# A change to a kernel

A Trainium2 kernel in raw Bass. Each change is traced through the code before it is run; then its result is given, and at the end why.

## The inputs

From the reference program:

~~~python
kernel_name = 'mk_adj_ffn_d1_adj_r2_3ca6a2'
_drawn_inputs = setup_inputs
def setup_inputs(seed: int=0):
    np.random.seed(seed)
    _w = jnp.asarray
    def _rec_inputs():
        import jax
        import jax.numpy as jnp
        _gk = jax.random.key(seed)
        x = -0.0002928 + 1 * jax.random.normal(jax.random.fold_in(_gk, 1), (128, 128, 128), jnp.float32)
        _a = jax.random.bernoulli(jax.random.fold_in(_gk, 2), 0.125, (128, 128))
        adj = _a.astype(jnp.int32)
        return (x, adj)
    x, adj = _rec_inputs()
    def _L0_gnn_setup():
        import jax, jax.numpy as jnp
        import numpy as np
        LEAKY_ALPHA = 0.2
        key = jax.random.key(seed)
        k1, k2, k3, k4 = jax.random.split(key, 4)
        B, N, Fin, Fout = (8, 1024, 128, 128)
        h = jax.random.normal(k1, (B, N, Fin), dtype=jnp.float32)
        adj = jax.random.randint(k2, (N, N), 0, 2, dtype=jnp.int32)
        W = jax.random.normal(k3, (Fin, Fout), dtype=jnp.float32) * (1.414 * (6.0 / (Fin + Fout)) ** 0.5)
        a = jax.random.normal(k4, (2 * Fout, 1), dtype=jnp.float32) * (1.414 * (6.0 / (2 * Fout + 1)) ** 0.5)
        return {'h': h, 'adj': adj, 'W': W, 'a': a}
    _L0_gnn_all = _L0_gnn_setup()
    _L0_gnn_in = {k: v for k, v in _L0_gnn_all.items() if k in ('W', 'a')}
    del _L0_gnn_all
    def _L0_ffn_setup():
        import jax, jax.numpy as jnp
        import numpy as np
        TOP_K = 2
        LN_EPS = 1e-05
        key = jax.random.key(seed)
        ks = jax.random.split(key, 8)
        B, S, D, E, H = (16, 512, 128, 8, 512)
        x = jax.random.normal(ks[0], (B, S, D), dtype=jnp.float32)
        Wr = jax.random.normal(ks[1], (D, E), dtype=jnp.float32) * 0.1
        br = jnp.zeros((E,), dtype=jnp.float32)
        ln_g = jnp.ones((E, D), dtype=jnp.float32)
        ln_b = jnp.zeros((E, D), dtype=jnp.float32)
        W1 = jax.random.normal(ks[2], (E, D, H), dtype=jnp.float32) * (1.0 / np.sqrt(D))
        b1 = jnp.zeros((E, H), dtype=jnp.float32)
        W2 = jax.random.normal(ks[3], (E, H, D), dtype=jnp.float32) * (1.0 / np.sqrt(H))
        b2 = jnp.zeros((E, D), dtype=jnp.float32)
        return {'x': x, 'Wr': Wr, 'br': br, 'ln_g': ln_g, 'ln_b': ln_b, 'W1': W1, 'b1': b1, 'W2': W2, 'b2': b2}
    _L0_ffn_all = _L0_ffn_setup()
    _L0_ffn_in = {k: v for k, v in _L0_ffn_all.items() if k in ('Wr', 'br', 'ln_g', 'ln_b', 'W1', 'b1', 'W2', 'b2')}
    del _L0_ffn_all
    return {'x': x, 'adj': adj, 'L0_gnn_W': _L0_gnn_in['W'], 'L0_gnn_a': _L0_gnn_in['a'], 'L0_ffn_Wr': _L0_ffn_in['Wr'], 'L0_ffn_br': _L0_ffn_in['br'], 'L0_ffn_ln_g': _L0_ffn_in['ln_g'], 'L0_ffn_ln_b': _L0_ffn_in['ln_b'], 'L0_ffn_W1': _L0_ffn_in['W1'], 'L0_ffn_b1': _L0_ffn_in['b1'], 'L0_ffn_W2': _L0_ffn_in['W2'], 'L0_ffn_b2': _L0_ffn_in['b2']}
def setup_inputs(seed=0):
    import zlib
    import numpy as np
    out = dict(_drawn_inputs(seed))
    spreads = {'L0_ffn_br': (0.0, 0.1),
     'L0_ffn_ln_g': (1.0, 0.2),
     'L0_ffn_ln_b': (0.0, 0.286),
     'L0_ffn_b1': (0.0, 0.288),
     'L0_ffn_b2': (0.0, 0.1)}
    factors = {}
    for name, (base, spread) in spreads.items():
        noise = np.random.default_rng([zlib.crc32(name.encode()), seed]).standard_normal(out[name].shape)
        drawn = base * np.exp(spread * noise) if base else spread * noise
        out[name] = jnp.asarray(drawn.astype(out[name].dtype))
    for name, factor in factors.items():
        out[name] = (out[name] * factor).astype(out[name].dtype)
    return out
~~~

## The kernel

This version passes the check below. Parts that the changes do not touch are left out, as marked.

~~~python
import concourse.bass as bass
from concourse import mybir
from contextlib import ExitStack
F32 = mybir.dt.float32
F16 = mybir.dt.float16
BF16 = mybir.dt.bfloat16
I32 = mybir.dt.int32
ALU = mybir.AluOpType
ACT = mybir.ActivationFunctionType
AXX = mybir.AxisListType.X
B, N, D = 128, 128, 128
E, H = 8, 512
HC = H // 128
GB = 4
NG = B // GB
CB = 8
BLK = 4 * GB
PAIRS = 2 * B * N
TP = 256
# ... lines 20 to 28 stand in the diff
def program(nc, x, adj, W, a, Wr, br, ln_g, ln_b, W1, b1, W2, b2, out):
    ctx = ExitStack()
    with ctx:
        def sb(name, shape, dt=F32):
            return ctx.enter_context(nc.sbuf_tensor(name, shape, dt))
        def sem(name):
            return ctx.enter_context(nc.semaphore(name))
        rows_d = nc.dram_tensor("rows_d", [E * CAP + TP, ROW], I32).ap()
        y_d = nc.dram_tensor("y_d", [PAIRS, D], F32).ap()
        ps = ctx.enter_context(nc.psum_tensor("ps", [128, 8, 512], F32))
        def bank(n):
            return ps[:, n, :].rearrange("p (b d) -> p b d", b=GB)
        ps_hT, ps_wh, ps_s, ps_pT, ps_att, ps_xT = (bank(n) for n in range(6))
        ps_l = ps[:, 6, 0:GB * E].rearrange("p (b e) -> p b e", e=E)
        ps_r = ps[:, 7, 0:BLK * E].rearrange("p (b e) -> p b e", e=E)
        ident = sb("ident", [128, 128])
        ident16 = sb("ident16", [128, 128], F16)
# ... lines 46 to 59 stand in the diff
        ident_b = sb("ident_b", [128, 128], BF16)
        w_gnn = sb("w_gnn", [128, 128])
        w_gnnT = sb("w_gnnT", [128, 128])
# ... lines 63 to 83 left out
        xhl = sb("xhl", [128, 4, GB, 2 * D], F16)
        st1 = sb("st1", [128, 2, GB, 6])
        mv1 = sb("mv1", [128, 2, GB, 2])
        nbias1 = sb("nbias1", [128, 2, GB])
        h = sb("h", [128, 2, GB, D])
        hT = sb("hT", [128, 2, GB, 128])
        wh = sb("wh", [128, 2, GB, D])
        e_sc = sb("e_sc", [128, 2, GB, 128])
# ... lines 92 to 95 left out
        pT = sb("pT", [128, 2, GB, 128])
        hp = sb("hp", [128, 2, GB, D])
        ex = sb("ex", [128, 2, GB, D])
# ... lines 99 to 104 stand in the diff
        nbias2 = sb("nbias2", [128, 2, GB])
        unsc = sb("unsc", [128, 2, GB])
        xn = sb("xn", [128, 2, GB, D])
        xnT = sb("xnT", [128, 2, GB, 128])
        lg = sb("lg", [128, BLK, E])
# ... lines 110 to 113 left out
        pick = sb("pick", [128, 2, BLK])
# ... lines 115 to 118 left out
        seen = sb("seen", [128, E])
        seen_b = sb("seen_b", [128, E], BF16)
        gap = sb("gap", [128, BLK])
        egap = sb("egap", [128, BLK])
# ... lines 123 to 142 stand in the diff
        s_cols = sem("s_cols")
        s_wT_T = sem("s_wT_T")
        s_wT = sem("s_wT")
# ... lines 146 to 148 left out
        s_prep = sem("s_prep")
# ... lines 150 to 155 left out
        s_b2_moved = sem("s_b2_moved")
        s_x_in = sem("s_x_in")
        s_veps_set = sem("s_veps_set")
# ... lines 159 to 165 stand in the diff
        s_hT = sem("s_hT")
        s_wh_ps = sem("s_wh_ps")
        s_wh = sem("s_wh")
        s_s_ps = sem("s_s_ps")
        s_relu = sem("s_relu")
        s_leaky = sem("s_leaky")
        s_nmx = sem("s_nmx")
        s_p = sem("s_p")
        s_pT_ps = sem("s_pT_ps")
        s_pT = sem("s_pT")
        s_att_ps = sem("s_att_ps")
        s_rsm = sem("s_rsm")
        s_rtot = sem("s_rtot")
        s_hp = sem("s_hp")
# ... lines 180 to 185 left out
        s_vq = sem("s_vq")
# ... lines 187 to 192 left out
        s_l_ps = sem("s_l_ps")
        s_l = sem("s_l")
        s_route = sem("s_route")
        s_gap = sem("s_gap")
        s_egap = sem("s_egap")
# ... lines 198 to 205 stand in the diff
        s_pads = sem("s_pads")
        s_rT_ps = sem("s_rT_ps")
        s_rT = sem("s_rT")
# ... lines 209 to 213 left out
        s_yw = sem("s_yw")
# ... lines 215 to 217 left out
        s_scat = [sem(f"s_scat{n}") for n in range(2)]
        s_rows_in = [sem(f"s_rows_in{n}") for n in range(RB)]
        s_y_out = [sem(f"s_y_out{n}") for n in range(YB)]
        s_y_in = [sem(f"s_y_in{n}") for n in range(2)]
        def since(n, first):
            return not isinstance(n, int) or n >= first
        class Chain:
            def __init__(self, eng, sem, base, steps):
                self.eng, self.sem, self.base, self.steps, self.n = eng, sem, base, steps, 0
            def __call__(self, ins):
                self.n += 1
                ins.then_inc(self.sem, 1)
                self.eng.wait_ge(self.sem, self.base + self.n)
            def end(self):
                assert self.n == self.steps, self.n
        def group(g):
            return not isinstance(g, int) or 0 <= g < NG
        def of(g, b=None):
# ... lines 236 to 249 stand in the diff
            return k == 1 and not (isinstance(s, int) and s < 5)
        TURNS_B = (NT - 2 - 2) // RB
        def phase_b(eng, slot):
# ... lines 253 to 259 left out
        def tile(t):
            return not isinstance(t, int) or 0 <= t < NT
# ... lines 262 to 279 left out
        def _(sp):
# ... lines 281 to 310 left out
            sp.wait_ge(s_b2_parts, 2)
            sp.dma_start(b2_hl[0:1, :], b2_h[:, :]).then_inc(s_b2_moved, 16)
            sp.dma_start(b2_hl[1:2, :], b2_l[:, :]).then_inc(s_b2_moved, 16)
            with sp.Fori(4, B // CB) as i:
                load_x(i)
            sp.wait_ge(s_tab, 1)
            for q in range(2):
                sp.wait_ge(s_scat[q], 128 * (NG // 2))
# ... lines 319 to 325 left out
            sp.wait_ge(s_pads, 16 * (E + 1))
            def load_rows(t, k):
                r = sp.value_load(tabs[0:1, bass.ds(t, 1)], min_val=0, max_val=E * CAP)
                sp.dma_start(row_in[:, k, :, :], rows_d[bass.ds(r, TP), :].rearrange("(c p) r -> p c r", p=128))\
                    .then_inc(s_rows_in[k], 16)
            for k in range(RB):
# ... lines 332 to 339 stand in the diff
                sp.wait_ge(s_y_out[q], 32 * NT // YB)
            yv = y_d.rearrange("(b n k) d -> n b (k d)", n=N, k=2)
            ov = out.rearrange("b n d -> n b d")
            def load_y(c, q):
                sp.dma_start(y_in(q), yv[:, bass.ds(c * CB, CB), :]).then_inc(s_y_in[q], 16)
            def store(c):
                sp.wait_ge(s_c_sum, c + 1)
                v = bass.ds(c * CB, CB)
                sp.dma_start(ov[:, v, :], x1[:, v, :]).then_inc(s_stored, 16)
# ... lines 349 to 354 left out
            for q in range(2):
                store(B // CB - 2 + q)
            sp.wait_ge(s_stored, 16 * (B // CB))
# ... lines 358 to 394 stand in the diff
                    pool.wait_ge(s_yw, s + 1)
                    pool.nop(nofuse=True)
# ... lines 397 to 410 stand in the diff
                    act.activation(w1h[:, e * H:(e + 1) * H], w_stage[:, 0, :], ACT.Copy,
# ... lines 412 to 421 stand in the diff
                    for b in range(GB):
# ... lines 423 to 429 stand in the diff
                        act.wait_ge(s_hT_ps, g - 1)
# ... lines 431 to 437 stand in the diff
                    act.activation(egap[:, :], gap[:, :], ACT.Exp).then_inc(s_egap, 1)
                g, q = s + 1, (k + 1) % 2
                if group(g):
                    act.wait_ge(s_pT_ps, g + 1)
                    if since(g, 2):
                        act.wait_ge(s_att_ps, g - 1)
                    act.copy(pT[:, q, :, :], ps_pT).then_inc(s_pT, 1)
                g, q = s - 1, (k - 1) % 2
                if group(g):
# ... lines 447 to 450 left out
                    act.nop(nofuse=True)
                    for b in range(GB):
# ... lines 453 to 489 stand in the diff
                t, q = s + 2, k % 2
                if tile(t):
                    act.wait_ge(s_rT_ps, t + 1)
                    if since(t, 2):
                        act.wait_ge(s_up_ps, t - 1)
                    act.copy(rT[:, q, :], ps_rT(q)).then_inc(s_rT, 1)
                t, q = s + 1, (k + 1) % 2
                if tile(t):
# ... lines 498 to 501 left out
                    for c in range(HC):
                        last = act.activation(hid(q)[:, c, :], ps_up(q)[:, c, :], ACT.Gelu,
                                              bias=b1c[:, bass.ds(e * HC + c, 1)], scale=1.0 / WS)
                    last.then_inc(s_gelu, 1)
# ... lines 506 to 528 stand in the diff
            prep(dve.tensor_tensor(mask_bias[:, :], mask_bias[:, :], ident[:, :], ALU.max))
            prep(dve.tensor_scalar(mask_bias[:, :], mask_bias[:, :], 1.0, -NEG, ALU.subtract, ALU.mult))
# ... lines 531 to 533 left out
            dve.memset(veps[:, :, :], 1.0).then_inc(s_veps_set, 1)
            dve.tensor_scalar(b2_h[:, :], b2_f[:, :], WS, None, ALU.mult).then_inc(s_b2_parts, 1)
            dve.wait_ge(s_b2_parts, 1)
            dve.scalar_tensor_tensor(b2_l[:, :], b2_f[:, :], WS, b2_h[:, :], ALU.mult, ALU.subtract).then_inc(s_b2_parts, 1)
            dve.wait_ge(s_cols_T, 1)
            dve.tensor_copy(cols[:, 0:50], ps[:, 0, 0:50]).then_inc(s_cols, 1)
            dve.wait_ge(s_cols, 1)
            dve.tensor_scalar(g_ws[:, :], cols[:, 32:40], WS, None, ALU.mult).then_inc(s_cols, 1)
            dve.wait_ge(s_wT_T, 1)
            dve.tensor_copy(w_gnnT[:, :], ps[:, 1, 0:128]).then_inc(s_wT, 1)
            dve.wait_ge(s_wa_mm, 1)
            dve.tensor_copy(br_rep[:, :], ps[:, 2, 2:2 + E])
            dve.tensor_copy(wa[:, :], ps[:, 2, 0:2]).then_inc(s_wa, 1)
# ... lines 547 to 549 left out
            def stats(g, q, st, s_stats):
                dve.nop(nofuse=True)
                for b in range(GB):
                    last = dve.bn_stats(st[:, q, b, :], x1_of(g, b))
                last.then_inc(s_stats, 1)
            def mean_variance(g, q, st, mv, s_stats, s_aggr):
                dve.wait_ge(s_stats, g + 1)
                dve.nop(nofuse=True)
                for b in range(GB):
                    last = dve.bn_aggr(mv[:, q, b, :], st[:, q, b, :])
                last.then_inc(s_aggr, 1)
            ALLE = [128, BLK, E]
            def picks(j, c):
                dve.wait_ge(s_l, j * 4 + 4)
                c(dve.tensor_tensor(lg[:, :, :], lg[:, :, :], spread(br_rep[:, :], ALLE, 1), ALU.add))
                for src, top, oh, n in ((lg, top1, oh1, 0), (lg2, top2, oh2, 1)):
# ... lines 566 to 571 left out
                    if n == 0:
                        c(dve.scalar_tensor_tensor(lg2[:, :, :], oh1[:, :, :], -3e38, lg[:, :, :], ALU.mult, ALU.add))
                        dve.tensor_copy(seen_b[:, :], seen[:, :]).then_inc(s_seen, 1)
                dve.tensor_tensor(both[:, :, :], oh1[:, :, :], oh2[:, :, :], ALU.add).then_inc(s_both, 1)
                dve.tensor_tensor(gap[:, :], top2[:, :], top1[:, :], ALU.subtract).then_inc(s_gap, 1)
            def places(j, c, k, ids_of):
                dve.wait_ge(s_both, j + 1)
                c(dve.tensor_reduce(blk_sum[:, :], both[:, :, :].rearrange("p b e -> p e b"), AXX, ALU.add))
                dve.tensor_tensor(seen[:, :], seen[:, :], blk_sum[:, :], ALU.add)
# ... lines 581 to 590 stand in the diff
                c(dve.tensor_tensor(lg2[:, :, :], rk[:, :, :], oh2[:, :, :], ALU.mult))
                dve.tensor_reduce(pos[:, 0, :], eq[:, :, :], AXX, ALU.add)
                c(dve.tensor_reduce(pos[:, 1, :], lg2[:, :, :], AXX, ALU.add))
            def rows(g, q, k):
# ... lines 595 to 607 stand in the diff
                    dve.scalar_tensor_tensor(w1l[:, v], w_stage[:, 0, :], g_ws[:, e:e + 1], w1h[:, v],
                                             ALU.mult, ALU.subtract).then_inc(s_w_lo, 1)
                    dve.wait_ge(s_w_hi, 2 * e + 2)
                    dve.scalar_tensor_tensor(w2l[:, v], w_stage[:, 1, :], WS, w2h[:, v],
                                             ALU.mult, ALU.subtract).then_inc(s_w_lo, 1)
                    if e == E - 1:
                        dve.wait_ge(s_b1_mm, E)
                        dve.tensor_tensor(b1c[:, :], ps[:, 7, 0:E * HC], cols[:, 0:E * HC], ALU.add).then_inc(s_b1c, 1)
                q, q1 = k % 2, (k + 1) % 2
                if group(s):
                    dve.wait_ge(s_p, s + 1)
                    dve.reciprocal(rsm[:, q, :], sm[:, q, :]).then_inc(s_rsm, 1)
                if group(s + 1):
                    dve.wait_ge(s_relu, s + 2)
# ... lines 622 to 656 stand in the diff
                if group(s):
# ... lines 658 to 666 stand in the diff
                                             ALU.max, ALU.add).then_inc(s_x1, 1)
                    dve.wait_ge(s_x1, s + 1)
# ... lines 669 to 674 left out
                if group(s):
                    mean_variance(s, q, st2, mv2, s_stats2, s_aggr2)
# ... lines 677 to 683 stand in the diff
                    c = Chain(dve, s_vq_chain, s * 3, 3)
                    c(dve.tensor_scalar(veps[:, q, GB:2 * GB], mv2[:, q, :, 1], EPS, None, ALU.add))
# ... lines 686 to 688 left out
                    dve.tensor_scalar(veps[:, q, 2 * GB:], veps[:, q, 2 * GB:], EPS, None, ALU.add).then_inc(s_vq, 1)
                if group(s - 1):
                    dve.wait_ge(s_xn_hi, s)
# ... lines 692 to 703 stand in the diff
            c(dve.tensor_scalar(jump[:, :], til[:, :], -float(TP), float(CAP), ALU.mult, ALU.add))
            c(dve.memset(ef[:, :], 0.0))
            c(dve.tensor_scalar(rf[:, :], tile_no[:, :], float(TP), None, ALU.mult))
            for e in range(1, E):
                c(dve.tensor_scalar(past[:, :], tile_no[:, :], t0[:, e:e + 1], None, ALU.is_ge))
                c(dve.tensor_tensor(ef[:, :], ef[:, :], past[:, :], ALU.add))
# ... lines 710 to 722 stand in the diff
                        dve.wait_ge(s_down_ps, t - 1)
                    dve.tensor_copy(hid_h(q), hid(q)).then_inc(s_hid_hi, 1)
                    dve.wait_ge(s_hid_hi, t + 1)
                    dve.tensor_tensor(hid_l(q), hid(q), hid_h(q), ALU.subtract).then_inc(s_hid_lo, 1)
            phase_b(dve, slot_b)
            with dve.Fori(0, B // CB // 2) as i:
                for q in range(2):
                    v = bass.ds(i * 2 * CB + q * CB, CB)
                    dve.wait_ge(s_y_in[q], i * 16 + 16)
                    dve.tensor_tensor(x1[:, v, :], x1[:, v, :], y_in(q)[:, :, 0:D], ALU.add).then_inc(s_c_half, 1)
                    dve.wait_ge(s_c_half, i * 2 + (q + 1))
                    dve.scalar_tensor_tensor(x1[:, v, :], x1[:, v, :], -1.0, y_in(q)[:, :, D:2 * D],
# ... lines 735 to 741 stand in the diff
            pe.wait_ge(s_cols, 1)
            pe.wait_ge(s_wT, 1)
            pe.matmul(ps[:, 2, 0:2], w_gnnT[:, :], cols[:, 48:50], start=True, stop=True)
            pe.matmul(ps[:, 2, 2:2 + E], ones_row[:, :], br_row[:, :], start=True, stop=True).then_inc(s_wa_mm, 1)
            pe.wait_ge(s_reps, 1)
            def transposes(dst, src, q):
                for b in range(GB):
# ... lines 749 to 782 stand in the diff
                    if since(g, 1):
                        pe.wait_ge(s_wh, g)
                    for b in range(GB):
                        last = pe.matmul(ps_wh[:, b, :], hT[:, q, b, :], w_gnn[:, :], start=True, stop=True)
                    last.then_inc(s_wh_ps, 1)
                    if since(g, 1):
                        pe.wait_ge(s_leaky, g)
                    pe.matmul(ps_s, ident_b[:, :], mask_b[:, :].unsqueeze(1).to_broadcast([128, GB, 128]),
                              start=True, stop=False)
                    pe.matmul(ps_s, wa2_rep[:, :], hT[:, q, :, :], start=False, stop=False)
# ... lines 793 to 798 stand in the diff
                    pe.wait_ge(s_b1c, 1)
                    if not (isinstance(j, int) and j == 0):
                        if since(j, 1):
                            pe.wait_ge(s_route, j * ROUTE)
# ... lines 803 to 808 left out
                    last = pe.matmul(ps_r, tri_b[:, :], both[:, :, :], start=False, stop=True)
                    last.then_inc(s_rank_ps, 1)
                g, q = s - 1, (k - 1) % 2
                if group(g):
# ... lines 813 to 817 left out
                    if since(g, 1):
                        pe.wait_ge(s_l, g)
                    for b in range(GB):
                        last = pe.matmul(ps_l[:, b, :], xnT[:, q, b, :], wr[:, :], start=True, stop=True)
                    last.then_inc(s_l_ps, 1)
            phase_a(pe, slot)
            pe.wait_ge(s_tab_chain, 1)
            pe.matmul(ps[:, 7, 0:E], ones_b[:, :], seen_b[:, :], start=True, stop=True).then_inc(s_cnt_ps, 1)
            pe.wait_ge(s_b2_moved, 32)
# ... lines 827 to 835 stand in the diff
                    pe.wait_ge(s_rows_in[kr], (t - kr) * (16 // RB) + 16)
                    if since(t, 2):
                        pe.wait_ge(s_rT, t - 1)
                    for part in range(2):
                        for c in range(2):
                            n = part * 2 + c
                            last = pe.transpose(ps_rT(q)[:, n * 128:(n + 1) * 128],
                                                row_in[:, kr, c, part * (D // 2):(part + 1) * (D // 2)].bitcast(F16), ident16[:, :])
# ... lines 844 to 850 stand in the diff
                    for c in range(HC):
                        v = bass.ds(e * H + c * 128, 128)
                        pe.matmul(ps_up(q)[:, c, :], w1h[:, v], rT[:, q, 0:TP], start=True, stop=False)
                        pe.matmul(ps_up(q)[:, c, :], w1h[:, v], rT[:, q, TP:], start=False, stop=False)
                        last = pe.matmul(ps_up(q)[:, c, :], w1l[:, v], rT[:, q, 0:TP], start=False, stop=True)
# ... lines 856 to 862 stand in the diff
                    pe.matmul(ps_y(q), ones2[:, :], b2_hl[:, bass.ds(e * D, D)].unsqueeze(1).to_broadcast([2, 2, D]),
                              start=True, stop=False)
                    for c in range(HC):
                        v = bass.ds(e * H + c * D, D)
                        for part, w in ((hid_h, w2h), (hid_l, w2h), (hid_h, w2l)):
                            for half in range(2):
                                last = pe.matmul(ps_y(q)[:, half, :], part(q)[:, c, half * 128:(half + 1) * 128], w[:, v],
                                                 start=False, stop=c == HC - 1 and w is w2l and half == 1)
                    last.then_inc(s_down_ps, 1)
# ... lines 872 to 893 left out
~~~

## The check

Each version is built for the chip and then run in the instruction-level simulator with its race detector on. The run must end, and the outputs must be finite and agree with the reference within bounds. A version can fail by a data race, a semaphore race, a deadlock, NaN or inf, wrong values, a read of memory that it has not written, or a refusal by the build. The simulator fills memory that was never written with NaN and refuses most reads of bytes that still belong to an earlier tile.

## Change 1, to the kernel above

~~~diff
--- before.py
+++ after.py
@@ -20,9 +20,10 @@
 NT = PAIRS // TP + E
 RB, YB = 8, 4
 CAP = B * N + TP
-ROW = D + 2
+META = 4
+ROW = D + META
 EPS = 1e-5
-ROUTE = 19
+ROUTE = 20
 SLOPE = 0.2
 NEG = -1e30
 WS = 64.0
@@ -46,14 +47,13 @@
         ones_b = sb("ones_b", [128, 128], BF16)
         tri_b = sb("tri_b", [128, 128], BF16)
         ones2 = sb("ones2", [2, 128], F16)
-        minus_half = sb("minus_half", [128, 3 * GB])
         rev = sb("rev", [128, E])
         ecap = sb("ecap", [128, E])
-        ids = sb("ids", [128, B, 2], I32)
+        ids = sb("ids", [128, B], I32)
         pad = sb("pad", [128, ROW], I32)
-        tile_no = sb("tile_no", [1, NT])
+        tile_no = sb("tile_no", [128, NT])
         iota_i = sb("iota_i", [128, 2 * E + NT], I32)
-        zero8 = sb("zero8", [1, E])
+        zero8 = sb("zero8", [128, E])
         adj_i = sb("adj_i", [128, 128], I32)
         mask_bias = sb("mask_bias", [128, 128])
         mask_b = sb("mask_b", [128, 128], BF16)
@@ -99,6 +99,9 @@
         st2 = sb("st2", [128, 2, GB, 6])
         mv2 = sb("mv2", [128, 2, GB, 2])
         veps = sb("veps", [128, 2, 3 * GB])
+        ln_v = sb("ln_v", [128, 3 * GB])
+        rinv0 = sb("rinv0", [128, 3 * GB])
+        newton = sb("newton", [128, 3 * GB])
         rinv = sb("rinv", [128, 2, 3 * GB])
         rec2 = sb("rec2", [128, 2, GB])
         rtot = sb("rtot", [128, 2, GB])
@@ -123,20 +126,24 @@
         den = sb("den", [128, BLK])
         rk = sb("rk", [128, BLK, E])
         pos = sb("pos", [128, 2, BLK])
-        meta = sb("meta", [128, 2, BLK, 2], I32)
-        row_out = sb("row_out", [128, 2, 2, GB, ROW], I32)
+        meta = sb("meta", [128, BLK, META])
+        row_out = sb("row_out", [128, 2, GB, ROW], I32)
         idx = sb("idx", [128, 2, 2 * GB], I32)
-        til_i = sb("til_i", [1, E], I32)
-        til = sb("til", [1, E])
-        t0 = sb("t0", [1, E + 1])
-        jump = sb("jump", [1, E])
-        past = sb("past", [1, NT])
-        rf = sb("rf", [1, NT])
-        ef = sb("ef", [1, NT])
+        til_i = sb("til_i", [128, E], I32)
+        til = sb("til", [128, E])
+        t0 = sb("t0", [128, E + 1])
+        jump = sb("jump", [128, E])
+        past = sb("past", [128, NT])
+        rf = sb("rf", [128, NT])
+        ef = sb("ef", [128, NT])
+        code = sb("code", [128, NT])
         tabs = sb("tabs", [1, 2 * NT + E], I32)
         row_in = sb("row_in", [128, RB, 2, ROW], I32)
         rT = sb("rT", [128, 2, 2 * TP], F16)
         yw = sb("yw", [128, YB, 2, D])
+        is_first = sb("is_first", [128, 2])
+        w_sel = sb("w_sel", [128, RB, 2])
+        y_idx = sb("y_idx", [128, RB, 2], I32)
         s_const = sem("s_const")
         s_w_rows = sem("s_w_rows")
         s_cols_T = sem("s_cols_T")
@@ -159,7 +166,11 @@
         s_stats1 = sem("s_stats1")
         s_aggr1 = sem("s_aggr1")
         s_veps1 = sem("s_veps1")
+        s_ln = sem("s_ln")
+        s_rinv0 = sem("s_rinv0")
+        s_newton = sem("s_newton")
         s_rinv = sem("s_rinv")
+        s_sel = sem("s_sel")
         s_nbias1 = sem("s_nbias1")
         s_h = sem("s_h")
         s_hT_ps = sem("s_hT_ps")
@@ -198,8 +209,7 @@
         s_both = sem("s_both")
         s_seen = sem("s_seen")
         s_rank_ps = sem("s_rank_ps")
-        s_rows1 = sem("s_rows1")
-        s_rows2 = sem("s_rows2")
+        s_rows = sem("s_rows")
         s_cnt_ps = sem("s_cnt_ps")
         s_tab_chain = sem("s_tab_chain")
         s_tab = sem("s_tab")
@@ -236,14 +246,14 @@
             return bass.ds(g * GB, GB) if b is None else bass.ds(g * GB + b, 1)
         def x1_of(g, b):
             return x1[:, of(g, b), :].rearrange("p a d -> p (a d)")
-        LOOP_A = 9
-        TURNS_A = (NG - 3 - LOOP_A) // 4
+        LOOP_A = 8
+        TURNS_A = (NG - 4 - LOOP_A) // 4
         def phase_a(eng, slot):
-            for s in range(-3, LOOP_A):
+            for s in range(-4, LOOP_A):
                 slot(s, s % 4, (s - 5) // 4)
             with eng.Fori(0, TURNS_A) as i:
                 for k in range(4):
-                    slot(i * 4 + (LOOP_A + k), (LOOP_A + k) % 4, i + (LOOP_A - 5) // 4)
+                    slot(i * 4 + (LOOP_A + k), (LOOP_A + k) % 4, i + (LOOP_A - 4) // 4)
             for s in range(LOOP_A + 4 * TURNS_A, NG + 5):
                 slot(s, s % 4, (s - 5) // 4)
         def routes(s, k):
@@ -332,8 +342,7 @@
                 load_rows(k, k)
             with sp.Fori(1, NT // RB) as i:
                 for k in range(RB):
-                    sp.wait_ge(s_rT_ps, i * RB + (k - RB + 1))
-                    sp.wait_ge(s_yw, i * RB + (k - RB + 1))
+                    sp.wait_ge(s_sel, i * (3 * RB) + 3 * (k - RB + 1))
                     sp.wait_ge(s_y_out[k % YB], i * (32 * RB // YB) + (k // YB - 1) * 32)
                     load_rows(i * RB + k, k)
             for q in range(YB):
@@ -358,37 +367,29 @@
         @block.gpsimd
         def _(pool):
             for t, v in ((ident, 0.0), (tri_b, 1.0), (ones_b, 1.0), (ones2, 1.0), (ones_row, 1.0),
-                         (minus_half, -0.5), (seen, 0.0), (zero8, 0.0)):
+                         (seen, 0.0), (zero8, 0.0)):
                 pool.memset(t[:, :], v).then_inc(s_const, 1)
             pool.memset(pad[:, 0:D], 0).then_inc(s_const, 1)
-            pool.memset(pad[:, D:D + 1], PAIRS).then_inc(s_const, 1)
+            pool.memset(pad[:, D:D + 1].bitcast(F32), PAIRS + 1.0).then_inc(s_const, 1)
             pool.memset(pad[:, D + 1:ROW], 0).then_inc(s_const, 1)
-            pool.iota(ids[:, :, :], pattern=[[2 * N, B], [1, 2]], base=0, channel_multiplier=2).then_inc(s_const, 1)
+            pool.iota(ids[:, :], pattern=[[2 * N, B]], base=1, channel_multiplier=2).then_inc(s_const, 1)
             pool.iota(iota_i[:, 0:E], pattern=[[-1, E]], base=E, channel_multiplier=0).then_inc(s_const, 1)
             pool.iota(iota_i[:, E:2 * E], pattern=[[CAP, E]], base=0, channel_multiplier=0).then_inc(s_const, 1)
             pool.iota(iota_i[:, 2 * E:], pattern=[[1, NT]], base=0, channel_multiplier=0).then_inc(s_const, 1)
-            pool.wait_ge(s_const, 15)
+            pool.wait_ge(s_const, 14)
             pool.affine_select(out=ident[:, :], in_=ident[:, :], compare_op=ALU.not_equal, fill=1.0, base=0,
                                pattern=[[-1, 128]], channel_multiplier=1).then_inc(s_const, 1)
             pool.affine_select(out=tri_b[:, :], in_=tri_b[:, :], compare_op=ALU.is_gt, fill=0.0, base=0,
                                pattern=[[1, 128]], channel_multiplier=-1).then_inc(s_const, 1)
             def slot(s, k, j):
-                if group(s) or group(s + 3):
-                    pool.wait_ge(s_veps_set, 1)
-                    if group(s + 3):
-                        pool.wait_ge(s_veps1, s + 4)
-                    if group(s):
-                        pool.wait_ge(s_vq, s + 1)
-                    pool.tensor_tensor(rinv[:, k % 2, :], veps[:, k % 2, :], minus_half[:, :], ALU.pow).then_inc(s_rinv, 1)
                 g, q = s - 5, (k - 5) % 2
                 if group(g):
-                    pool.wait_ge(s_rows1, g + 1)
-                    pool.wait_ge(s_rows2, g + 1)
+                    pool.wait_ge(s_rows, g + 1)
                     pool.nop(nofuse=True)
                     for n in range(2 * GB):
                         pool.indirect_dma_start(
                             rows_d[:, :], bass.IndirectOffsetOnAxis(ap=idx[:, q, n:n + 1], axis=0),
-                            row_out[:, q, n // GB, n % GB, :], None).then_inc(s_scat[q], 16)
+                            row_out[:, q, n % GB, :], None).then_inc(s_scat[q], 16)
             phase_a(pool, slot)
             def slot_b(s, k):
                 if tile(s) and not (isinstance(s, int) and s < 0):
@@ -397,14 +398,14 @@
                     for c in range(2):
                         pool.indirect_dma_start(
                             y_d[:, :],
-                            bass.IndirectOffsetOnAxis(ap=row_in[:, k, c, D:D + 1], axis=0),
+                            bass.IndirectOffsetOnAxis(ap=y_idx[:, k, c:c + 1], axis=0),
                             yw[:, k % YB, c, :], None, bounds_check=PAIRS - 1,
                             oob_is_err=False).then_inc(s_y_out[k % YB], 16)
             phase_b(pool, slot_b)
         @block.scalar
         def _(act):
             def slot(s, k, j):
-                if isinstance(s, int) and s + 3 < E:
+                if isinstance(s, int) and 0 <= s + 3 < E:
                     e = s + 3
                     act.wait_ge(s_cols, 2)
                     act.wait_ge(s_w_staged, 16 * (2 * e + 1))
@@ -412,10 +413,30 @@
                                    scale=g_ws[:, e:e + 1]).then_inc(s_w_hi, 1)
                     act.wait_ge(s_w_staged, 16 * (2 * e + 2))
                     act.activation(w2h[:, e * H:(e + 1) * H], w_stage[:, 1, :], ACT.Copy, scale=WS).then_inc(s_w_hi, 1)
+                if group(s + 3) or group(s - 1):
+                    if group(s + 3):
+                        act.wait_ge(s_veps1, s + 4)
+                    if group(s - 1):
+                        act.wait_ge(s_vq, s)
+                    act.activation(ln_v[:, :], veps[:, (k + 1) % 2, :], ACT.Ln).then_inc(s_ln, 1)
+                    act.wait_ge(s_ln, s + 4)
+                    act.activation(rinv0[:, :], ln_v[:, :], ACT.Exp, scale=-0.5).then_inc(s_rinv0, 1)
+                g, q = s + 2, k % 2
+                if group(g):
+                    act.wait_ge(s_wh_ps, g + 1)
+                    if since(g, 2):
+                        act.wait_ge(s_att_ps, g - 1)
+                    act.copy(wh[:, q, :, :], ps_wh).then_inc(s_wh, 1)
                 g, q = s, k % 2
                 if group(g):
                     act.wait_ge(s_hp, g + 1)
                     act.activation(ex[:, q, :, :], hp[:, q, :, :], ACT.Exp).then_inc(s_ex, 1)
+                g, q = s + 2, k % 2
+                if group(g):
+                    act.wait_ge(s_s_ps, g + 1)
+                    if since(g, 2):
+                        act.wait_ge(s_leaky, g - 1)
+                    act.activation(e_sc[:, q, :, :], ps_s, ACT.Relu, scale=SLOPE - 1.0).then_inc(s_relu, 1)
                 g, q = s + 1, (k + 1) % 2
                 if group(g):
                     act.wait_ge(s_nmx, g + 1)
@@ -423,7 +444,7 @@
                         last = act.activation(p[:, q, b, :], p[:, q, b, :], ACT.Exp, bias=nmx[:, q, b:b + 1],
                                               accum_out=sm[:, q, b:b + 1])
                     last.then_inc(s_p, 1)
-                g, q = s + 2, k % 2
+                g, q = s + 3, (k + 3) % 2
                 if group(g):
                     act.wait_ge(s_nbias1, g + 1)
                     if since(g, 2):
@@ -431,7 +452,7 @@
                     act.nop(nofuse=True)
                     for b in range(GB):
                         last = act.activation(h[:, q, b, :], x1_of(g, b), ACT.Identity, bias=nbias1[:, q, b:b + 1],
-                                              scale=rinv[:, 1 - q, b:b + 1])
+                                              scale=rinv[:, q, b:b + 1])
                     last.then_inc(s_h, 1)
                 if routes(s, k):
                     act.wait_ge(s_gap, j + 1)
@@ -453,37 +474,18 @@
                         last = act.activation(xn[:, q, b, :], x1_of(g, b), ACT.Identity, bias=nbias2[:, q, b:b + 1],
                                               scale=rtot[:, q, b:b + 1])
                     last.then_inc(s_xn, 1)
-                g, q = s + 2, k % 2
+                g, q = s + 3, (k + 3) % 2
                 if group(g):
                     act.wait_ge(s_hT_ps, g + 1)
                     if since(g, 2):
                         act.wait_ge(s_s_ps, g - 1)
                     act.copy(hT[:, q, :, :], ps_hT).then_inc(s_hT, 1)
-                g, q = s - 5, (k - 5) % 2
-                if group(g):
-                    if since(g, 2):
-                        act.wait_ge(s_scat[q], (g - q) * 64)
-                    act.wait_ge(s_rows1, g + 1)
-                    act.copy(row_out[:, q, 1, :, 0:D].bitcast(F16),
-                             row_out[:, q, 0, :, 0:D].bitcast(F16)).then_inc(s_rows2, 1)
-                g, q = s + 2, k % 2
-                if group(g):
-                    act.wait_ge(s_wh_ps, g + 1)
-                    if since(g, 2):
-                        act.wait_ge(s_att_ps, g - 1)
-                    act.copy(wh[:, q, :, :], ps_wh).then_inc(s_wh, 1)
                 g, q = s - 1, (k - 1) % 2
                 if group(g):
                     act.wait_ge(s_xT_ps, g + 1)
                     if since(g, 2):
                         act.wait_ge(s_l_ps, g - 1)
                     act.copy(xnT[:, q, :, :], ps_xT).then_inc(s_xT, 1)
-                g, q = s + 2, k % 2
-                if group(g):
-                    act.wait_ge(s_s_ps, g + 1)
-                    if since(g, 2):
-                        act.wait_ge(s_leaky, g - 1)
-                    act.activation(e_sc[:, q, :, :], ps_s, ACT.Relu, scale=SLOPE - 1.0).then_inc(s_relu, 1)
             phase_a(act, slot)
             act.wait_ge(s_tab, 1)
             def slot_b(s, k):
@@ -506,23 +508,24 @@
                 t, q = s, k % 2
                 if tile(t):
                     act.wait_ge(s_down_ps, t + 1)
+                    act.wait_ge(s_sel, 3 * t + 3)
                     r = k % YB
                     if since(t, YB):
                         act.wait_ge(s_y_out[r], (t - r) * (32 // YB))
                     for c in range(2):
                         last = act.activation(yw[:, r, c, :], ps_y(q)[:, c, :], ACT.Copy,
-                                              scale=row_in[:, k, c, D + 1:ROW].bitcast(F32))
+                                              scale=w_sel[:, k, c:c + 1])
                     last.then_inc(s_yw, 1)
             phase_b(act, slot_b)
         @block.vector
         def _(dve):
             def spread(ap, shape, dim):
                 return ap.unsqueeze(dim).to_broadcast(shape)
-            dve.wait_ge(s_const, 17)
+            dve.wait_ge(s_const, 16)
             dve.tensor_copy(ident16[:, :], ident[:, :])
             dve.tensor_copy(rev[:, :], iota_i[:, 0:E])
             dve.tensor_copy(ecap[:, :], iota_i[:, E:2 * E])
-            dve.tensor_copy(tile_no[:, :], iota_i[0:1, 2 * E:]).then_inc(s_prep, 1)
+            dve.tensor_copy(tile_no[:, :], iota_i[:, 2 * E:]).then_inc(s_prep, 1)
             dve.wait_ge(s_w_rows, 16 * 9)
             prep = Chain(dve, s_prep, 1, 4)
             prep(dve.tensor_scalar(mask_bias[:, :], adj_i[:, :], 0.0, None, ALU.is_gt))
@@ -581,10 +584,11 @@
                 dve.wait_ge(s_egap, j + 1)
                 c(dve.tensor_scalar(den[:, :], egap[:, :], 1.0, None, ALU.add))
                 c(dve.reciprocal(den[:, :], den[:, :]))
-                c(dve.tensor_scalar(meta[:, 0, :, 1].bitcast(F32), den[:, :], 1.0 / WS, None, ALU.mult))
-                dve.tensor_tensor(meta[:, 1, :, 1].bitcast(F32), meta[:, 0, :, 1].bitcast(F32), egap[:, :], ALU.mult)
-                for n in range(2):
-                    dve.tensor_copy(meta[:, n, :, 0], ids[:, ids_of, n])
+                c(dve.tensor_scalar(den[:, :], den[:, :], 1.0 / WS, None, ALU.mult))
+                c(dve.tensor_tensor(meta[:, :, 3], den[:, :], egap[:, :], ALU.mult))
+                dve.tensor_tensor(meta[:, :, 2], den[:, :], meta[:, :, 3], ALU.subtract)
+                dve.tensor_copy(meta[:, :, 1], pick[:, 0, :])
+                dve.tensor_copy(meta[:, :, 0], ids[:, ids_of])
                 dve.wait_ge(s_rank_ps, j + 1)
                 c(dve.tensor_tensor(rk[:, :, :], ps_r, spread(ecap[:, :], ALLE, 1), ALU.add))
                 dve.tensor_tensor(eq[:, :, :], rk[:, :, :], oh1[:, :, :], ALU.mult)
@@ -595,13 +599,12 @@
                 if since(g, 2):
                     dve.wait_ge(s_scat[q], (g - q) * 64)
                 dve.wait_ge(s_xn_lo, g + 1)
-                dve.tensor_copy(row_out[:, q, 0, :, 0:D].bitcast(F16), xhl[:, k, :, :])
-                for n in range(2):
-                    dve.tensor_copy(row_out[:, q, n, :, D:ROW], meta[:, n, k * GB:(k + 1) * GB, :])
+                dve.tensor_copy(row_out[:, q, :, 0:D].bitcast(F16), xhl[:, k, :, :])
+                dve.tensor_copy(row_out[:, q, :, D:ROW].bitcast(F32), meta[:, k * GB:(k + 1) * GB, :])
                 dve.tensor_copy(idx[:, q, :].rearrange("p (n b) -> p n b", n=2),
-                                pos[:, :, k * GB:(k + 1) * GB]).then_inc(s_rows1, 1)
+                                pos[:, :, k * GB:(k + 1) * GB]).then_inc(s_rows, 1)
             def slot(s, k, j):
-                if isinstance(s, int) and s + 3 < E:
+                if isinstance(s, int) and 0 <= s + 3 < E:
                     e = s + 3
                     v = slice(e * H, (e + 1) * H)
                     dve.wait_ge(s_w_hi, 2 * e + 1)
@@ -622,35 +625,47 @@
                     if since(s, 1):
                         dve.wait_ge(s_pT_ps, s)
                     dve.tensor_tensor(p[:, q1, :, :], ps_s, e_sc[:, q1, :, :], ALU.add).then_inc(s_leaky, 1)
+                norms = group(s + 3) or group(s - 1)
+                if norms:
+                    dve.wait_ge(s_rinv0, s + 4)
+                    dve.tensor_tensor(newton[:, :], rinv0[:, :], rinv0[:, :], ALU.mult).then_inc(s_newton, 1)
                 if group(s):
                     dve.wait_ge(s_rsm, s + 1)
                     dve.wait_ge(s_att_ps, s + 1)
                     dve.tensor_tensor(hp[:, q, :, :], ps_att, spread(rsm[:, q, :], [128, GB, D], 2),
                                       ALU.mult).then_inc(s_hp, 1)
+                if norms:
+                    dve.wait_ge(s_newton, 2 * s + 9)
+                    dve.scalar_tensor_tensor(newton[:, :], newton[:, :], -0.5, veps[:, q1, :],
+                                             ALU.mult, ALU.mult).then_inc(s_newton, 1)
                 if group(s + 1):
                     dve.wait_ge(s_leaky, s + 2)
                     dve.tensor_reduce(nmx[:, q1, :], p[:, q1, :, :], AXX, ALU.max, negate=True).then_inc(s_nmx, 1)
-                if group(s + 2) or group(s - 1):
-                    dve.wait_ge(s_rinv, s + 3)
-                if group(s + 2):
-                    dve.scalar_tensor_tensor(nbias1[:, q, :], mv1[:, q, :, 0], -1.0, rinv[:, q1, 0:GB],
+                if norms:
+                    dve.wait_ge(s_newton, 2 * s + 10)
+                    dve.scalar_tensor_tensor(rinv[:, q1, :], newton[:, :], 1.5, rinv0[:, :],
+                                             ALU.add, ALU.mult).then_inc(s_rinv, 1)
+                if group(s + 4):
+                    dve.wait_ge(s_x_in, (s + 4 - q) * 8 + 16)
+                    stats(s + 4, q, st1, s_stats1)
+                if norms:
+                    dve.wait_ge(s_rinv, s + 4)
+                if group(s + 3):
+                    dve.scalar_tensor_tensor(nbias1[:, q1, :], mv1[:, q1, :, 0], -1.0, rinv[:, q1, 0:GB],
                                              ALU.mult, ALU.mult).then_inc(s_nbias1, 1)
                 if group(s - 1):
                     dve.tensor_tensor(rtot[:, q1, :], rinv[:, q1, GB:2 * GB], rinv[:, q1, 2 * GB:], ALU.mult).then_inc(s_rtot, 1)
                     dve.tensor_tensor(unsc[:, q1, :], veps[:, q1, 2 * GB:], rinv[:, q1, 2 * GB:], ALU.mult)
-                if group(s + 3):
-                    dve.wait_ge(s_x_in, (s + 3 - q1) * 8 + 16)
-                    stats(s + 3, q1, st1, s_stats1)
+                if group(s - 2):
+                    dve.wait_ge(s_l_ps, s - 1)
+                    dve.tensor_tensor(lg[:, (k + 2) % 4 * GB:((k + 2) % 4 + 1) * GB, :], ps_l,
+                                      spread(unsc[:, q, :], [128, GB, E], 2), ALU.mult).then_inc(s_l, 1)
                 if group(s - 1):
                     dve.wait_ge(s_rtot, s)
                     dve.scalar_tensor_tensor(nbias2[:, q1, :], mv2[:, q1, :, 0], -1.0, rtot[:, q1, :],
                                              ALU.mult, ALU.mult).then_inc(s_scales, 1)
-                if group(s - 2):
-                    dve.wait_ge(s_l_ps, s - 1)
-                    dve.tensor_tensor(lg[:, (k + 2) % 4 * GB:((k + 2) % 4 + 1) * GB, :], ps_l,
-                                      spread(unsc[:, q, :], [128, GB, E], 2), ALU.mult).then_inc(s_l, 1)
-                if group(s + 3):
-                    mean_variance(s + 3, q1, st1, mv1, s_stats1, s_aggr1)
+                if group(s + 4):
+                    mean_variance(s + 4, q, st1, mv1, s_stats1, s_aggr1)
                 if routes(s, k):
                     c = Chain(dve, s_route, j * ROUTE, ROUTE)
                     picks(j, c)
@@ -658,9 +673,9 @@
                     dve.wait_ge(s_ex, s + 1)
                     dve.scalar_tensor_tensor(x1[:, of(s), :], ex[:, q, :, :], 1.0, x1[:, of(s), :],
                                              ALU.min, ALU.add).then_inc(s_elu, 1)
-                if group(s + 3):
-                    dve.wait_ge(s_aggr1, s + 4)
-                    dve.tensor_scalar(veps[:, q, 0:GB], mv1[:, q1, :, 1], EPS, None, ALU.add).then_inc(s_veps1, 1)
+                if group(s + 4):
+                    dve.wait_ge(s_aggr1, s + 5)
+                    dve.tensor_scalar(veps[:, q, 0:GB], mv1[:, q, :, 1], EPS, None, ALU.add).then_inc(s_veps1, 1)
                 if group(s):
                     dve.wait_ge(s_elu, s + 1)
                     dve.scalar_tensor_tensor(x1[:, of(s), :], hp[:, q, :, :], 0.0, x1[:, of(s), :],
@@ -677,7 +692,7 @@
                 if group(s - 1):
                     dve.wait_ge(s_xn, s)
                     if since(s, 5):
-                        dve.wait_ge(s_rows1, s - 4)
+                        dve.wait_ge(s_rows, s - 4)
                     dve.tensor_copy(xhl[:, (k + 3) % 4, :, 0:D], xn[:, q1, :, :]).then_inc(s_xn_hi, 1)
                 if group(s):
                     dve.wait_ge(s_aggr2, s + 1)
@@ -692,12 +707,12 @@
                     dve.tensor_tensor(xhl[:, (k + 3) % 4, :, D:2 * D], xn[:, q1, :, :], xhl[:, (k + 3) % 4, :, 0:D],
                                       ALU.subtract).then_inc(s_xn_lo, 1)
             phase_a(dve, slot)
-            c = Chain(dve, s_tab_chain, 0, 34)
+            c = Chain(dve, s_tab_chain, 0, 33)
             c(dve.tensor_copy(seen_b[:, :], seen[:, :]))
             dve.wait_ge(s_cnt_ps, 1)
             dve.memset(t0[:, 0:1], 0.0)
             dve.tensor_copy(tabs[:, 2 * NT:], ps[0:1, 7, 0:E])
-            c(dve.tensor_scalar(til_i[:, :], ps[0:1, 7, 0:E], TP - 1.0, None, ALU.add))
+            c(dve.tensor_scalar(til_i[:, :], ps[:, 7, 0:E], TP - 1.0, None, ALU.add))
             c(dve.tensor_scalar(til_i[:, :], til_i[:, :], TP.bit_length() - 1, None, ALU.logical_shift_right))
             c(dve.tensor_copy(til[:, :], til_i[:, :]))
             c(dve.tensor_tensor_scan(t0[:, 1:], til[:, :], zero8[:, :], 0.0, ALU.add, ALU.add))
@@ -710,13 +725,23 @@
                 c(dve.scalar_tensor_tensor(rf[:, :], past[:, :], jump[:, e - 1:e], rf[:, :], ALU.mult, ALU.add))
             c(dve.tensor_scalar(past[:, :], tile_no[:, :], t0[:, E:E + 1], None, ALU.is_lt))
             c(dve.scalar_tensor_tensor(rf[:, :], rf[:, :], -float(E * CAP), past[:, :], ALU.add, ALU.mult))
-            c(dve.tensor_scalar(tabs[:, 0:NT], rf[:, :], float(E * CAP), None, ALU.add))
-            c(dve.tensor_copy(tabs[:, NT:2 * NT], ef[:, :]))
-            c(dve.memset(past[:, :], 0.0))
+            c(dve.tensor_scalar(tabs[:, 0:NT], rf[0:1, :], float(E * CAP), None, ALU.add))
+            c(dve.tensor_scalar(code[:, :], ef[:, :], -1.0, float(E), ALU.mult, ALU.add))
             c.end()
-            dve.memset(past[:, :], 0.0).then_inc(s_tab, 1)
+            dve.tensor_copy(tabs[:, NT:2 * NT], ef[0:1, :]).then_inc(s_tab, 1)
             def slot_b(s, k):
-                t, q = s + 1, (k + 1) % 2
+                t, q, kr = s + 1, (k + 1) % 2, (k + 1) % RB
+                if tile(t):
+                    meta_in = row_in[:, kr, :, D:ROW].bitcast(F32)
+                    dve.wait_ge(s_rT_ps, t + 1)
+                    dve.nop(nofuse=True)
+                    dve.tensor_scalar(is_first[:, :], meta_in[:, :, 1], code[:, bass.ds(t, 1)], None,
+                                      ALU.is_equal).then_inc(s_sel, 1)
+                    dve.wait_ge(s_sel, 3 * t + 1)
+                    dve.tensor_tensor(y_idx[:, kr, :], meta_in[:, :, 0], is_first[:, :], ALU.subtract)
+                    dve.tensor_tensor(w_sel[:, kr, :], meta_in[:, :, 2], is_first[:, :], ALU.mult).then_inc(s_sel, 1)
+                    dve.wait_ge(s_sel, 3 * t + 2)
+                    dve.tensor_tensor(w_sel[:, kr, :], w_sel[:, kr, :], meta_in[:, :, 3], ALU.add).then_inc(s_sel, 1)
                 if tile(t):
                     dve.wait_ge(s_gelu, t + 1)
                     if since(t, 2):
@@ -735,7 +760,7 @@
                                              ALU.add, ALU.add).then_inc(s_c_sum, 1)
         @block.tensor
         def _(pe):
-            pe.wait_ge(s_const, 17)
+            pe.wait_ge(s_const, 16)
             pe.wait_ge(s_w_rows, 16 * 9)
             pe.transpose(ps[:, 0, 0:50], small_rows[0:50, :], ident[0:50, 0:50]).then_inc(s_cols_T, 1)
             pe.transpose(ps[:, 1, 0:128], w_gnn[:, :], ident[:, :]).then_inc(s_wT_T, 1)
@@ -749,34 +774,13 @@
                     last = pe.transpose(dst[:, b, :], src[:, q, b, :], ident[:, :])
                 return last
             def slot(s, k, j):
-                if isinstance(s, int) and s + 3 < E:
+                if isinstance(s, int) and 0 <= s + 3 < E:
                     e = s + 3
                     pe.wait_ge(s_w_staged, 16 * (2 * e + 1))
                     for c in range(HC):
                         last = pe.matmul(ps[:, 7, e * HC + c:e * HC + c + 1], w_stage[:, 0, c * 128:(c + 1) * 128],
                                          cols[:, 40 + e:41 + e], start=True, stop=True)
                     last.then_inc(s_b1_mm, 1)
-                g, q = s + 1, (k + 1) % 2
-                if group(g):
-                    pe.wait_ge(s_p, g + 1)
-                    if since(g, 1):
-                        pe.wait_ge(s_pT, g)
-                    transposes(ps_pT, p, q).then_inc(s_pT_ps, 1)
-                g, q = s + 2, k % 2
-                if group(g):
-                    pe.wait_ge(s_h, g + 1)
-                    if since(g, 1):
-                        pe.wait_ge(s_hT, g)
-                    transposes(ps_hT, h, q).then_inc(s_hT_ps, 1)
-                g, q = s + 1, (k + 1) % 2
-                if group(g):
-                    pe.wait_ge(s_pT, g + 1)
-                    pe.wait_ge(s_wh, g + 1)
-                    if since(g, 1):
-                        pe.wait_ge(s_hp, g)
-                    for b in range(GB):
-                        last = pe.matmul(ps_att[:, b, :], pT[:, q, b, :], wh[:, q, b, :], start=True, stop=True)
-                    last.then_inc(s_att_ps, 1)
                 g, q = s + 2, k % 2
                 if group(g):
                     pe.wait_ge(s_hT, g + 1)
@@ -793,6 +797,27 @@
                     for b in range(GB):
                         last = pe.matmul(ps_s[:, b, :], hT[:, q, b, :], wa1_rep[:, :], start=False, stop=b == GB - 1)
                     last.then_inc(s_s_ps, 1)
+                g, q = s + 1, (k + 1) % 2
+                if group(g):
+                    pe.wait_ge(s_p, g + 1)
+                    if since(g, 1):
+                        pe.wait_ge(s_pT, g)
+                    transposes(ps_pT, p, q).then_inc(s_pT_ps, 1)
+                g, q = s + 3, (k + 3) % 2
+                if group(g):
+                    pe.wait_ge(s_h, g + 1)
+                    if since(g, 1):
+                        pe.wait_ge(s_hT, g)
+                    transposes(ps_hT, h, q).then_inc(s_hT_ps, 1)
+                g, q = s + 1, (k + 1) % 2
+                if group(g):
+                    pe.wait_ge(s_pT, g + 1)
+                    pe.wait_ge(s_wh, g + 1)
+                    if since(g, 1):
+                        pe.wait_ge(s_hp, g)
+                    for b in range(GB):
+                        last = pe.matmul(ps_att[:, b, :], pT[:, q, b, :], wh[:, q, b, :], start=True, stop=True)
+                    last.then_inc(s_att_ps, 1)
                 if routes(s, k):
                     pe.wait_ge(s_seen, j + 1)
                     pe.wait_ge(s_both, j + 1)
@@ -827,9 +852,12 @@
             pe.wait_ge(s_tab, 1)
             expert_of = {}
             def expert(t, k):
-                if k not in expert_of:
-                    expert_of[k] = pe.value_load(tabs[0:1, bass.ds(t + NT, 1)], min_val=0, max_val=E - 1)
-                return expert_of.pop(k)
+                e = expert_of.get(k)
+                if e is None:
+                    e = pe.value_load(tabs[0:1, bass.ds(t + NT, 1)], min_val=0, max_val=E - 1)
+                expert_of.clear()
+                expert_of[k] = e
+                return e
             def slot_b(s, k):
                 t, q, kr = s + 2, k % 2, (k + 2) % RB
                 if tile(t):
@@ -844,7 +872,7 @@
                     last.then_inc(s_rT_ps, 1)
                 t, q = s + 1, (k + 1) % 2
                 if tile(t):
-                    e = pe.value_load(tabs[0:1, bass.ds(t + NT, 1)], min_val=0, max_val=E - 1)
+                    e = expert(t, (k + 1) % RB)
                     pe.wait_ge(s_rT, t + 1)
                     if since(t, 2):
                         pe.wait_ge(s_gelu, t - 1)
@@ -856,7 +884,7 @@
                     last.then_inc(s_up_ps, 1)
                 t, q = s, k % 2
                 if tile(t):
-                    e = pe.value_load(tabs[0:1, bass.ds(t + NT, 1)], min_val=0, max_val=E - 1)
+                    e = expert(t, k)
                     pe.wait_ge(s_hid_lo, t + 1)
                     if since(t, 2):
                         pe.wait_ge(s_yw, t - 1)
~~~

### Trace

1. Hunks in order:
 - Constants: `META = 4`, ROW 132, `ROUTE = 20`.
 - `minus_half` is dropped. `ids` is now [128, B]. `tile_no`, `zero8`, `til`, `t0`, `past`, `rf` and `ef` grow to 128 partitions.
 - New buffers: `ln_v`, `rinv0`, `newton`, `code`, `is_first`, `w_sel`, `y_idx`; `meta` and `row_out` are reshaped.
 - New semaphores: `s_ln`, `s_rinv0`, `s_newton`, `s_sel`, `s_rows`.
 - `phase_a` starts at -4, with LOOP_A 8.
 - SP: `load_rows` waits on `s_sel`.
 - Pool: 14 constant increments, the `ALU.pow` is removed, scatters read one `row_out`, y scatters use `y_idx`.
 - ACT: Ln and Exp produce `rinv0`; wh and relu copies move; h and hT are for group s+3; the row copy is gone; the yw scale is `w_sel`.
 - DVE: Newton step, stats for s+4, new meta, table rows on 128 partitions, selection in `slot_b`.
 - PE: wh and scores move ahead of pT, hT is for s+3, `expert` cache.

2. Do the constant counts agree? Memsets: five plus `seen` and `zero8` make 7, three on `pad` make 10, four iotas make 14. `pool.wait_ge(s_const, 14)` matches. Two affine_selects give 16, and DVE and PE wait for 16. This closes.

3. ROUTE: the den/meta part had three chained calls (add, reciprocal, scale); now add, reciprocal, scale and the `meta[:, :, 3]` product, four. 19 + 1 = 20. The table chain loses copy and memset at its end and gains `code`: 34 - 2 + 1 = 33. Both agree.

4. Loop shape: TURNS_A = (32-4-8)//4 = 5. Unrolled s = -4..7, loop s = 8..27, tail 28..36. In the loop `group(s + 4)` reaches 31 at s=27, valid. `routes` is true for k=1, s=9, with j = i + (8-4)//4 = i+1; at s=9, (9-5)//4 = 1. At i=4, s=25, j=5. The tail has s=29, j=6 and s=33, j=7. Correct.

5. Weight staging: `0 <= s + 3 < E` excludes s=-4 and takes s=-3..4, all unrolled. Closed.

6. Does ACT read a `veps` that is written? For s=-3, `act.wait_ge(s_veps1, s + 4)` is 1. DVE at s=-4 handles group 0 with q = 0: stats, aggr (`s_aggr1` ≥ 1), then `veps[:, q, 0:GB]` with the inc to 1. ACT reads `veps[:, (k + 1) % 2, :]` with k=1, so slot 0. The other 2*GB columns come from `dve.memset(veps[:, :, :], 1.0)`, earlier in the DVE's FIFO than the increment. At s=1 `s_vq` ≥ 1 is added; group 0 wrote slot 0 at DVE s=0, and (1+1)%2 = 0. Closed.

7. ACT counts: the pair runs when `group(s + 3) or group(s - 1)`, s=-3..32 without a gap. The first Ln raises `s_ln` to 1, and the wait is s+4 = 1. The Exp raises `s_rinv0` to 1. DVE waits `s_rinv0` ≥ s+4 = 1 at s=-3. This agrees.

8. Does the DVE Newton step count from the same slot? `norms = group(s + 3) or group(s - 1)`. At s=-4: group(-1) and group(-5) are both false, so nothing increments. At s=-3: group(0) is true. The lines:
 - `dve.tensor_tensor(newton...).then_inc(s_newton, 1)`: value 1.
 - `group(s)` is false at -3, so nothing intervenes.
 - `dve.wait_ge(s_newton, 2 * s + 9)`: 2*(-3)+9 = 3.
 The value at the wait is 1. In general each norms slot gives two increments, so the first one of slot s leaves 2(s+3)+1 = 2s+7, while the wait asks 2s+9.

9. Can another instruction raise `s_newton`? Its semaphore is introduced by this diff, so the unchanged left-out lines cannot name it. The only increments are the first product and the `scalar_tensor_tensor` behind the wait, both on DVE. The wait sits on the DVE's own stream, ahead of every later increment. Nothing can bring the value from 1 to 3. The following wait `2 * s + 10` asks 4 where 2 would be available, off by the same 2. The offset would fit a first norms slot of s=-4, which `phase_a` does enter, but `group(-1)` keeps the step from running there. The neighbouring `s_rinv` wait of s+4 gives 1 at s=-3, consistent with a first norms slot of -3. So DVE stops at s=-3.

10. What follows: DVE never issues rinv or nbias1. ACT has issued its weight casts and Ln/Exp, then at s=-3 group(s+3)=0 waits `s_nbias1` ≥ 1. Pool waits for `s_rows`, PE for `s_h`. All stop.

11. Does something else go wrong before that? Before the stop only constants, preparation, stats and the first Ln/Exp run. `pad[:, D:D + 1].bitcast(F32)` is a 4-byte view of a 4-byte buffer. `rinv0` and `newton` are SBUF fp32, legal for ACT and DVE. The first `newton` product reads `rinv0` after `s_rinv0`. `ln_v` has its own `s_ln` wait before Exp reads it. No race shows there.

12. Remaining places, briefly:
 - `rinv0` is overwritten by ACT at s+1 after it waits `s_nbias1` or `s_vq`, both later on DVE than the rinv read.
 - `s_sel` counts three per tile: waits 3t+1, 3t+2 and 3t+3 match.
 - SP reload waits 3(i*8+k-7), the full count of tile t-8, correct.
 - `expert` holds one key only; after slot s it holds k and the next slot asks k+2 first, so it reloads each time and no stale register is used.
 - `til_i` reads `ps[:, 7, 0:E]`, filled on 128 rows by `ones_b`.

13. Weighing: the self-wait on `s_newton` at s=-3 is certain on every schedule and precedes all output. No operand seen suggests a refusal, and no race shows before it. The forecast is a deadlock, with DVE waiting for 3 while the semaphore stays at 1.

Verdict before the run: it deadlocks (chance of passing: 3 in 100).

### Result

The version deadlocked.

~~~text
DeadlockException: Deadlock detected!
simulate(): machine quiescent with 42 timeline(s) still parked — deadlock:
  core 0 I-1279: parked on SemWait { wait: SyncWait { sync_type: semaphore, id: 127, ant_name: Some("s_nbias1"), wait_mode: sem_ge_imm, wait_value: Some(1), wait_reg: None }, receive_overhead_ns: 4 }
  core 0 I-3190: parked on SemWait { wait: SyncWait { sync_type: semaphore, id: 124, ant_name: Some("s_newton"), wait_mode: sem_ge_imm, wait_value: Some(3), wait_reg: None }, receive_overhead_ns: 7 }
  core 0 I-5449: parked on SemWait { wait: SyncWait { sync_type: semaphore, id: 128, ant_name: Some("s_h"), wait_mode: sem_ge_imm, wait_value: Some(1), wait_reg: None }, receive_overhead_ns: 29 }
[cut]
~~~

## Trying a fix

Steps 8 and 9 found this fault: the parked `s_newton` wait for 3 is their wait at s=-3, and the parked `s_nbias1` and `s_h` waits for 1 follow from it. The message is cut. Both `s_newton` waits must ask two fewer: `2 * s + 7` and `2 * s + 8`.

~~~diff
--- before.py
+++ after.py
@@ -636,5 +636,5 @@
                                       ALU.mult).then_inc(s_hp, 1)
                 if norms:
-                    dve.wait_ge(s_newton, 2 * s + 9)
+                    dve.wait_ge(s_newton, 2 * s + 7)
                     dve.scalar_tensor_tensor(newton[:, :], newton[:, :], -0.5, veps[:, q1, :],
                                              ALU.mult, ALU.mult).then_inc(s_newton, 1)
@@ -643,5 +643,5 @@
                     dve.tensor_reduce(nmx[:, q1, :], p[:, q1, :, :], AXX, ALU.max, negate=True).then_inc(s_nmx, 1)
                 if norms:
-                    dve.wait_ge(s_newton, 2 * s + 10)
+                    dve.wait_ge(s_newton, 2 * s + 8)
                     dve.scalar_tensor_tensor(rinv[:, q1, :], newton[:, :], 1.5, rinv0[:, :],
                                              ALU.add, ALU.mult).then_inc(s_rinv, 1)
~~~

At s=-3 the waits now ask 1 and 2, which the two increments supply; at s=32 they ask 71 and 72, the counts after 36 slots. Each wait still covers the product before it. The risk is a fault the stop hid, in the reordered slots or the expert selection. The printed counts there (`s_rinv0`, `s_sel`, `ROUTE`, the table chain) agree and no circular wait shows, so a pass is likely, with the left-out lines the main doubt. Chance of passing: 87 in 100.

The patched version passed the check.

The run confirms that the two lowered `s_newton` waits cure the deadlock and that nothing it hid fails the check; the patched version was not run on a chip. Each wait still covers the `newton` write before it, so no order and no part of the change is given up. The two edits passed together, so neither is proven alone. At s=32 the count is 71 after the first increment of the 36th norms slot and 72 after the second, so "the counts after 36 slots" above holds for 72 alone.

## Why change 1 failed

The rule comes from the code: a `wait_ge` must be met by increments that do not stand behind it. Before the change no such self-wait stood here: Pool computed `rinv` with `ALU.pow`, and DVE waited for that with a count that matched its first trip.

A chip would hang too: the Trainium skill's page "Debugging Trainium Hangs" lists an unsatisfiable semaphore wait as a cause.

The trace in hindsight. The forecast was right. Step 8 decided it, and step 9 closed it by showing that no increment elsewhere can help. Step 10's ACT and PE waits match the message; its Pool wait on `s_rows` is not in the printed part.

Step 11 is false where it says "only constants, preparation, stats and the first Ln/Exp run" before the stop: at s = -3, `0 <= s + 3 < E` holds with e = 0, so the weight branch stands ahead of the blocked wait on DVE, and so does the first `newton` product.

The recounts of 14 and 16 constants, ROUTE 20, chain 33, TURNS_A 5 and three `s_sel` per tile hold. The patched version keeps these lines and passes.

To carry over. When a change adds semaphore waits with a target linear in the slot number to a software pipeline, evaluate each target at the first slot where its guard is true, not at the first slot the loop enters, and compare it with the increments that do not stand behind the wait.
